# Reordering of attention, router and normalisation work across four of the five engines of the batch loop, with matching changes to the tail ring and to buffer aliases

A Trainium2 kernel in raw Bass, reviewed for correctness before it was run.

## The reference

~~~python
import numpy as np
import jax
import jax.numpy as jnp
def _softmax(x, axis=-1):
    return jax.nn.softmax(x, axis=axis)
def _gelu(x):
    return jax.nn.gelu(x, approximate=True)
def _silu(x):
    return jax.nn.silu(x)
def _sigmoid(x):
    return jax.nn.sigmoid(x)
def _layernorm(x, axis=-1, eps=1e-05):
    m = jnp.mean(x, axis=axis, keepdims=True)
    v = jnp.var(x, axis=axis, keepdims=True)
    return (x - m) / jnp.sqrt(v + eps)
def _scatter_add(tgt, idx, src, axis=0):
    return tgt.at[idx].add(src)
def _segment_sum(src, seg, n):
    return jax.ops.segment_sum(src, seg, n)
kernel_name = 'mk_adaln_d1_jaxref_r8_cdbb3a'
def setup_inputs(seed: int=0):
    np.random.seed(seed)
    _w = jnp.asarray
    def _L0_attn_setup():
        import jax, jax.numpy as jnp
        import numpy as np
        B, S, HID, QK, H = (2, 256, 256, 256, 16)
        DK, DV = (QK // H, HID // H)
        EPS = 1e-05
        key = jax.random.key(seed)
        ks = jax.random.split(key, 8)
        sd = 1.0 / np.sqrt(HID)
        inp = {'x': jax.random.normal(ks[0], (B, S, HID), jnp.float32), 'wq': jax.random.normal(ks[1], (HID, QK), jnp.float32) * sd, 'bq': jnp.zeros((QK,), jnp.float32), 'wk': jax.random.normal(ks[2], (HID, QK), jnp.float32) * sd, 'bk': jnp.zeros((QK,), jnp.float32), 'wv': jax.random.normal(ks[3], (HID, HID), jnp.float32) * sd, 'bv': jnp.zeros((HID,), jnp.float32), 'wg': jax.random.normal(ks[4], (HID, HID), jnp.float32) * sd, 'bg': jnp.zeros((HID,), jnp.float32), 'wo': jax.random.normal(ks[5], (HID, HID), jnp.float32) * sd, 'bo': jnp.zeros((HID,), jnp.float32), 'gn_w': jnp.ones((HID,), jnp.float32), 'gn_b': jnp.zeros((HID,), jnp.float32), 'gamma': 1.0 - jnp.exp(jnp.linspace(-np.log(32.0), -np.log(512.0), H)).astype(jnp.float32)}
        return inp
    _L0_attn_in = _L0_attn_setup()
    def _L0_ffn_setup():
        import jax, jax.numpy as jnp
        import numpy as np
        NUM_EXPERTS = 8
        TOP_K = 2
        EMB = 256
        MLP = 512
        B, S = (4, 128)
        key = jax.random.key(seed)
        ks = jax.random.split(key, 5)
        scale_x = 1.0
        return {'x': jax.random.normal(ks[0], (B, S, EMB), dtype=jnp.float32), 'gate_kernel': jax.random.normal(ks[1], (EMB, NUM_EXPERTS), dtype=jnp.float32) / np.sqrt(EMB), 'w0_kernel': jax.random.normal(ks[2], (NUM_EXPERTS, EMB, MLP), dtype=jnp.float32) / np.sqrt(EMB), 'w1_kernel': jax.random.normal(ks[3], (NUM_EXPERTS, EMB, MLP), dtype=jnp.float32) / np.sqrt(EMB), 'wo_kernel': jax.random.normal(ks[4], (NUM_EXPERTS, MLP, EMB), dtype=jnp.float32) / np.sqrt(MLP)}
    _L0_ffn_in = _L0_ffn_setup()
    _L0_c = _w((lambda *s: np.random.randn(*s).astype(np.float32) * 0.05)(4, 256))
    _L0_wmod = _w((lambda *s: np.random.randn(*s).astype(np.float32) * 0.05)(256, 6 * 256) * 256 ** (-0.5))
    _d = {'L0_attn_x': _L0_attn_in['x'], 'L0_attn_wq': _L0_attn_in['wq'], 'L0_attn_bq': _L0_attn_in['bq'], 'L0_attn_wk': _L0_attn_in['wk'], 'L0_attn_bk': _L0_attn_in['bk'], 'L0_attn_wv': _L0_attn_in['wv'], 'L0_attn_bv': _L0_attn_in['bv'], 'L0_attn_wg': _L0_attn_in['wg'], 'L0_attn_bg': _L0_attn_in['bg'], 'L0_attn_wo': _L0_attn_in['wo'], 'L0_attn_bo': _L0_attn_in['bo'], 'L0_attn_gn_w': _L0_attn_in['gn_w'], 'L0_attn_gn_b': _L0_attn_in['gn_b'], 'L0_attn_gamma': _L0_attn_in['gamma'], 'L0_ffn_gate_kernel': _L0_ffn_in['gate_kernel'], 'L0_ffn_w0_kernel': _L0_ffn_in['w0_kernel'], 'L0_ffn_w1_kernel': _L0_ffn_in['w1_kernel'], 'L0_ffn_wo_kernel': _L0_ffn_in['wo_kernel'], 'L0_c': _L0_c, 'L0_wmod': _L0_wmod}
    _x0 = _d['L0_attn_x']
    _d['L0_attn_x'] = jax.random.normal(jax.random.fold_in(jax.random.key(seed), 1), (4, 512, 256), dtype=_x0.dtype)
    del _x0
    return _d
def reference(L0_attn_x, L0_attn_wq, L0_attn_bq, L0_attn_wk, L0_attn_bk, L0_attn_wv, L0_attn_bv, L0_attn_wg, L0_attn_bg, L0_attn_wo, L0_attn_bo, L0_attn_gn_w, L0_attn_gn_b, L0_attn_gamma, L0_ffn_gate_kernel, L0_ffn_w0_kernel, L0_ffn_w1_kernel, L0_ffn_wo_kernel, L0_c, L0_wmod):
    def _L0_attn_ref(x, wq, bq, wk, bk, wv, bv, wg, bg, wo, bo, gn_w, gn_b, gamma):
        import jax, jax.numpy as jnp
        import numpy as np
        B, S, HID, QK, H = (2, 256, 256, 256, 16)
        DK, DV = (QK // H, HID // H)
        EPS = 1e-05
        b, s, hid = x.shape
        h = gamma.shape[0]
        dk = wq.shape[1] // h
        dv = hid // h
        q = (x @ wq + bq).reshape(b, s, h, dk).transpose(0, 2, 1, 3)
        k = (x @ wk + bk).reshape(b, s, h, dk).transpose(0, 2, 1, 3)
        v = (x @ wv + bv).reshape(b, s, h, dv).transpose(0, 2, 1, 3)
        idx = jnp.arange(s)
        diff = idx[:, None] - idx[None, :]
        expn = jnp.maximum(diff, 0).astype(x.dtype)
        dmask = jnp.where(diff >= 0, gamma[:, None, None] ** expn, 0.0)
        scores = jnp.einsum('bhnd,bhmd->bhnm', q, k) * dmask
        ret = jnp.einsum('bhnm,bhmv->bhnv', scores, v)
        mean = ret.mean(axis=(2, 3), keepdims=True)
        var = ((ret - mean) ** 2).mean(axis=(2, 3), keepdims=True)
        norm = (ret - mean) * jax.lax.rsqrt(var + EPS)
        norm = norm * gn_w.reshape(h, dv)[None, :, None, :] + gn_b.reshape(h, dv)[None, :, None, :]
        ro = norm.transpose(0, 2, 1, 3).reshape(b, s, hid)
        gate = jax.nn.silu(x @ wg + bg)
        out = gate * ro @ wo + bo
        return out
    def _L0_ffn_ref(x, gate_kernel, w0_kernel, w1_kernel, wo_kernel):
        import jax, jax.numpy as jnp
        import numpy as np
        NUM_EXPERTS = 8
        TOP_K = 2
        EMB = 256
        MLP = 512
        B, S = (4, 128)
        gate_logits = jnp.einsum('bsd,de->bse', x, gate_kernel)
        top_k_weights, top_k_indices = jax.lax.top_k(gate_logits, TOP_K)
        top_k_weights = jax.nn.softmax(top_k_weights.astype(jnp.float32), axis=-1).astype(x.dtype)
        one_hot = jax.nn.one_hot(top_k_indices, NUM_EXPERTS, dtype=x.dtype)
        combine = jnp.einsum('bsk,bske->bse', top_k_weights, one_hot)
        h0 = jnp.einsum('bsd,edm->bsem', x, w0_kernel)
        h1 = jnp.einsum('bsd,edm->bsem', x, w1_kernel)
        inter = jax.nn.silu(h0) * h1
        out = jnp.einsum('bse,bsem,emd->bsd', combine, inter, wo_kernel)
        return out
    x = L0_attn_x
    mod = (_silu(L0_c) @ L0_wmod).reshape(L0_c.shape[0], 6, 1, -1)
    sa, ca, ga, sb, cb, gb = (mod[:, 0], mod[:, 1], mod[:, 2], mod[:, 3], mod[:, 4], mod[:, 5])
    ga = (2 * (ga >= 0) - 1) * jnp.maximum(jnp.abs(ga), 0.25)
    gb = (2 * (gb >= 0) - 1) * jnp.maximum(jnp.abs(gb), 0.25)
    h = _layernorm(x, axis=-1) * (1 + ca) + sa
    x = x + ga * _L0_attn_ref(h, L0_attn_wq, L0_attn_bq, L0_attn_wk, L0_attn_bk, L0_attn_wv, L0_attn_bv, L0_attn_wg, L0_attn_bg, L0_attn_wo, L0_attn_bo, L0_attn_gn_w, L0_attn_gn_b, L0_attn_gamma)
    h = _layernorm(x, axis=-1) * (1 + cb) + sb
    x = x + gb * _L0_ffn_ref(h, L0_ffn_gate_kernel, L0_ffn_w0_kernel, L0_ffn_w1_kernel, L0_ffn_wo_kernel)
    return x
_drawn_inputs = setup_inputs
def setup_inputs(seed=0):
    import zlib
    import numpy as np
    out = dict(_drawn_inputs(seed))
    spreads = {'L0_attn_bq': (0.0, 0.45),
     'L0_attn_bk': (0.0, 0.39),
     'L0_attn_bv': (0.0, 0.381),
     'L0_attn_bg': (0.0, 0.438),
     'L0_attn_bo': (0.0, 0.286),
     'L0_attn_gn_w': (1.0, 0.2),
     'L0_attn_gn_b': (0.0, 0.416)}
    factors = {}
    for name, (base, spread) in spreads.items():
        noise = np.random.default_rng([zlib.crc32(name.encode()), seed]).standard_normal(out[name].shape)
        drawn = base * np.exp(spread * noise) if base else spread * noise
        out[name] = jnp.asarray(drawn.astype(out[name].dtype))
    for name, factor in factors.items():
        out[name] = (out[name] * factor).astype(out[name].dtype)
    return out
~~~

## The kernel before

This version passed the check below.

Parts that the change does not touch are left out, as marked.

~~~python
from contextlib import ExitStack
import concourse.bass as bass
from concourse import mybir
F32 = mybir.dt.float32
F32R = mybir.dt.float32r
I32 = mybir.dt.int32
U32 = mybir.dt.uint32
ALU = mybir.AluOpType
ACT = mybir.ActivationFunctionType
AX = mybir.AxisListType
P = 128
B, S, D = 4, 512, 256
H, DH = 16, 16
FT = D // P
HPT = H // FT
NC = S // P
NTOK = B * S
E, F = 8, 512
KF = F // P
TOPK = 2
EPS = 1e-5
COMB, TOK, GB, ROW = D, D + E, D + E + 1, D + E + 1 + D
META = ROW - D
REGION = NTOK + P
PAD_ROW = E * REGION
N_TILES = (NTOK * TOPK + E * (P - 1)) // P
EARLY = 9
assert EARLY <= -(-((B - 2) * S * TOPK - E * (P - 1)) // P)
WE = FT * F * 2 + KF * D
CH = 64
NCH = S // CH
PAIRS = 4
SETS = 2
def front_items():
    per_batch = [("hT0", "act"), ("hT1", "act"), ("q0", "act"), ("q1", "act"), ("k0", "act"), ("k1", "act"),
                 ("v01", "dve"), ("kd01", "dve"), ("kd23", "dve"), ("v23", "dve"), ("g0", "act"), ("g1", "act")]
    per_batch += [(f"s{u}{j}", "dve") for u in range(SETS) for j in range(PAIRS)]
    g1 = ("g1", "act")
    last = [x for x in per_batch if x != g1] + [g1]
    return [(b, n, w) for b in range(B) for n, w in (last if b == B - 1 else per_batch)]
def tail_items():
    items = []
    for b in range(B + 1):
        if b >= 2:
            items.append((b - 2, "rank", "dve"))
        if b >= 1:
            items += [(b - 1, n, "dve") for n in ("gn", "wo01", "wo23")]
        if b == B - 1:
            items.append((b, "counts", "dve"))
        if b < B:
            items += [(b, "stE", "dve"), (b, "stO", "dve")]
        if b == B - 1:
            items += [(b, "firsts", "dve"), (b, "fold", "dve")]
        if b >= 1:
            items += [(b - 1, "h2T0", "act"), (b - 1, "h2T1", "act"), (b - 1, "logits", "dve")]
    return items + [(B - 1, "rank", "dve")]
LATER = ("h2T0", "h2T1", "logits", "rank")
class Ring:
    def __init__(self, items, banks, full, drained):
        self.place = {(b, n): i for i, (b, n, _) in enumerate(items)}
        self.who = [w for _, _, w in items]
        self.banks, self.full, self.drained = banks, full, drained
    def bank(self, b, name):
        return self.banks[self.place[b, name] % len(self.banks)]
    def filled(self, b, name):
        return self.place[b, name] + 1
    def drain_of(self, i):
        w = self.who[i]
        return self.drained[w], self.who[:i + 1].count(w)
    def drains(self, b, name):
        return self.drain_of(self.place[b, name])
    def free(self, b, name, back=None):
        i = self.place[b, name] - (back or len(self.banks))
        return self.drain_of(i) if i >= 0 else None
def adaln_block(nc, x, wq, bq, wk, bk, wv, bv, wg, bg, wo, bo, gn_w, gn_b, gamma,
                gate_k, w0, w1, wo_e, c, wmod, out):
    ctx = ExitStack()
    with ctx:
        offset = {}
        def sb(name, shape, dt=F32):
            offset[name] = nc.sbuf_base
            return ctx.enter_context(nc.sbuf_tensor(name, shape, dt))
        def sem(name):
            return ctx.enter_context(nc.semaphore(name))
        ctx.enter_context(nc.allow_non_contiguous_dma(reason="small vectors"))
        routed = nc.dram_tensor("routed", [PAD_ROW + P, ROW], F32, kind="Internal").ap()
        gb_dram = nc.dram_tensor("gb_dram", [B, D], F32, kind="Internal").ap()
        gsc_dram = nc.dram_tensor("gsc_dram", [B, 3 * D], F32, kind="Internal").ap()
# ... lines 89 to 115 left out
        hT = sb("hT", [P, FT, S])
        parts = sb("parts", [P, FT, S])
        stm, state = (parts[:, u, 0:FT * 2 * DH * (NCH - 1)]
                      .rearrange("p (f d c) -> p f d c", f=FT, c=NCH - 1) for u in range(2))
        qT = parts
        kT, qd = sb("kT", [P, FT, S]), sb("qd", [P, FT, S])
        qeo = sb("qeo", [P, FT, NCH, 2, CH])
        vx = sb("vx", [P, NC, 2 * D])
        kd = xn
        z = sb("z", [P, FT, S])
        sm = sb("sm", [P, SETS, PAIRS, 2, FT, 2, CH])
        smf = sm[:, :, :, :, :, :, :].rearrange("p u j t f q n -> p u (j t f q n)")
        ro = smf[:, 0, FT * S:2 * FT * S].rearrange("p (f n) -> p f n", f=FT)
        th = smf[:, 1, 0:FT * S].rearrange("p (f n) -> p f n", f=FT)
        gst, gmv, gav, gd, gd2, gve, grs, gA, gt, gB = (
            sb("gst", [P, FT, 2, 6]), sb("gmv", [P, FT, 2]), sb("gav", [P, FT, 2]), sb("gd", [P, FT]),
            sb("gd2", [P, FT]), sb("gve", [P, FT]), sb("grs", [P, FT]), sb("gA", [P, FT]),
            sb("gt", [P, FT]), sb("gB", [P, FT]))
        st2, mv2 = sb("st2", [P, NC, 6]), sb("mv2", [P, NC, 2])
        ve2, nm2, rs2, nmr2 = (sb(n, [P, NC]) for n in ("ve2", "nm2", "rs2", "nmr2"))
        h2 = sb("h2", [P, NC, ROW])
        h2T = [hT, hT, qd, hT]
        st1 = st2
        wob = sb("wob", [P, FT, D])
        tmpl = z[:, :, :].rearrange("p k n -> p (k n)")[:, 0:ROW]
        modrow, msgn, mmag = (we[:, E - 2, u * D:(u + 1) * D] for u in range(3))
        siluT = we[:, E - 2, 3 * D:3 * D + FT * 32].rearrange("p (k b) -> p k b", k=FT)
        zeros, idch = h2[:, 0, 0:CH], h2[:, 1, 0:CH]
        c_s, c_t = kT[0:B, 0, 0:D], kT[0:B, 1, 0:D]
        vrow = kT[:, 0, D:D + P]
        lg, mx, ix = sb("lg", [P, NC, E]), sb("mx", [P, NC, 8]), sb("ix", [P, NC, 8], U32)
        ixf, oh, msk, cmb = (sb("ixf", [P, NC, 2]), sb("oh", [P, 2, NC, E]), sb("msk", [P, NC, E]),
                             sb("cmb", [P, 2, NC, E]))
        vd, vt, pk = sb("vd", [P, NC]), sb("vt", [P, NC]), sb("pk", [P, 2, NC])
# ... lines 150 to 178 left out
        ps = [ctx.enter_context(nc.psum_tensor(f"ps{i}", [P, 512], F32)) for i in range(8)]
# ... lines 180 to 214 left out
        VECS, CONSTS = 16 * 5, 12
        SCATTERS = 16 * TOPK * NC
# ... lines 217 to 221 left out
        def run_steps(eng, step, first=0):
            loops = (N_TILES - 1 - EARLY) // 4
            for i in range(first, EARLY):
                step(i, i)
            eng.wait_ge(tab_ready, 4)
            with eng.Fori(0, loops) as j:
                loop_loads[0] = 2 * j
# ... lines 229 to 265 left out
        def _(sp):
# ... lines 267 to 277 left out
            sp.dma_start(wmod_s[:, :, 2 * D:6 * D], wmod_v[:, :, 2 * D:6 * D]).then_inc(wmod_late, 16)
            sp.dma_start(wg_s[:, :, :], wk_v(wg)).then_inc(wg_in, 16)
            for b in range(1, B):
                load_x(b)
# ... lines 282 to 303 left out
            for b in range(B):
                p = b - 1
                sp.wait_ge(front.full, front.filled(b, "q0"))
                if b == B - 1:
                    sp.wait_ge(gb_out, 16)
                load_expert(2 * b)
                sp.wait_ge(front.full, front.filled(b, "k0"))
                load_expert(2 * b + 1)
                if p >= 0:
# ... lines 313 to 320 left out
            def load_rows(i, s):
                r = sp.value_load(table(i)[0:1, 0, bass.ds(i, 1)], min_val=0, max_val=PAD_ROW)
                sp.wait_ge(row_used, i + 1)
                sp.dma_start(rows[s % 2], routed[bass.ds(r, P), :]).then_inc(row_in[s % 2], 16)
            sp.wait_ge(tab_ready, 2)
            sp.wait_ge(scattered, SCATTERS * (B - 2))
            for i in range(EARLY):
# ... lines 328 to 335 left out
                if i == 7:
# ... lines 337 to 339 left out
                    for e in range(E):
                        r = sp.value_load(padi[0:1, e:e + 1], min_val=0, max_val=PAD_ROW - P)
                        sp.dma_start(routed[bass.ds(r, P), :], tmpl).then_inc(pad_out, 16)
            sp.wait_ge(tab_ready, 4)
            sp.wait_ge(tmpl_out, 16)
            sp.wait_ge(pad_out, 16 * E)
# ... lines 346 to 357 left out
        def _(pool):
# ... lines 359 to 396 left out
            def group_power(b):
                wait(pool, tail.drains(b, "gn"))
                g.tensor_tensor(grs[:, :], gve[:, :], mhalf[:, 0:FT], ALU.pow).then_inc(grstd, 1)
            def decay_q(b, ft):
                if b == 0 and ft == 0:
                    pool.wait_ge(setup_done, 1)
                pool.wait_ge(qt_ready, FT * b + ft + 1)
                g.tensor_tensor(qd[:, ft, :].rearrange("p (c n) -> p c n", c=NCH),
                                qT[:, ft, :].rearrange("p (c n) -> p c n", c=NCH),
                                qdec[:, ft, 0:CH].unsqueeze(1).broadcast_to([P, NCH, CH]),
                                ALU.mult).then_inc(qd_ready, 1)
            def modulate(b):
                hv = h2[:, :, 0:D]
                pool.wait_ge(sbcb_in, 16 * (b + 1))
                pool.wait_ge(tail.full, tail.filled(b, "h2T1"))
                g.tensor_tensor(hv, hv, sbcb[:, D:2 * D].unsqueeze(1).broadcast_to([P, NC, D]),
                                ALU.mult).then_inc(h2m_ready, 1)
# ... lines 414 to 416 left out
            def scale_wo(b):
                if b:
                    pool.wait_ge(tail.full, tail.filled(b - 1, "wo23"))
                pool.wait_ge(ga_in[b % 2], 16 * (b // 2 + 1))
                g.tensor_tensor(wob[:, :, :], wo_s[:, :, :], ga_bc[:, b % 2:b % 2 + 1, :].broadcast_to([P, FT, D]),
# ... lines 422 to 433 left out
                if 0 in tiles:
                    settle(pool, [(idx_ready, b + 1), (row_ready, b + 1), (gb_rows, 16 * NC * (b + 1)),
                                  (h2_ready, b + 1)], pool_passed)
                for t in tiles:
                    for k in range(TOPK):
                        g.indirect_dma_start(routed, bass.IndirectOffsetOnAxis(ap=idx[:, k, t:t + 1], axis=0),
                                             h2[:, t, :], None).then_inc(scattered, 16)
            pool.sem_inc(added_ok, 4)
            pool.wait_ge(const_ready, CONSTS)
            first_scale(0)
            for b in range(B):
                p = b - 1
                if p >= 0:
                    group_power(p)
                decay_q(b, 0)
                decay_q(b, 1)
                if p >= 1:
                    scatter(p - 1, range(NC))
                if p >= 0:
                    second_scale(p)
                if b == 0:
                    for later in range(1, B):
                        first_scale(later)
                    pool.wait_ge(wo_in, 16 * 2)
                scale_wo(b)
                add_bias(b)
                if p >= 0:
                    modulate(p)
# ... lines 462 to 484 left out
            for i in range(EARLY):
# ... lines 486 to 490 left out
                if i == EARLY - 4:
                    pool.wait_ge(tab_ready, 4)
            pool.wait_ge(x2_last, 16)
            loops = (N_TILES - 3 - EARLY) // 4
# ... lines 495 to 500 left out
        def _(act):
            a = nc.scalar
            act.wait_ge(c_in, 16)
            a.activation(c_t, c_s, ACT.Tanh, scale=0.5).then_inc(tanh_c, 1)
            act.dma_start(gam_bc[:, :], gamma.partition_broadcast(P)).then_inc(gam_in, 16)
            for u, d in enumerate((bq, bk, bg, gn_w, gn_b)):
                act.dma_start(vrow[FT * u:FT * u + FT, :], d.rearrange("(k p) -> k p", p=P)).then_inc(vec_in, 16)
            act.dma_start(bv_bc[:, :], bv.partition_broadcast(P)).then_inc(bv_in, 16)
            def normed(b):
                act.wait_ge(shift1, b + 1)
                if b:
                    act.wait_ge(tail.full, tail.filled(b - 1, "stO"))
                for t in range(NC):
                    i = NC * b + t
                    a.activation(xn[:, t, :], tile_of_x(i), ACT.Identity, scale=rs1[:, i:i + 1],
                                 bias=nmr1[:, i:i + 1]).then_inc(xn_ready, 1)
            def features(b):
                for ft in range(FT):
                    act.wait_ge(front.full, front.filled(b, f"hT{ft}"))
                    a.activation(hT[:, ft, :], front.bank(b, f"hT{ft}")[:, :], ACT.Identity,
                                 scale=ca1T[:, ft, b:b + 1], bias=saT[:, ft, b:b + 1])\
                        .then_inc(front.drained["act"], 1)
            def queries(b):
                for ft in range(FT):
                    act.wait_ge(front.full, front.filled(b, f"q{ft}"))
                    src = front.bank(b, f"q{ft}")[:, :]
                    a.activation(qT[:, ft, :], src, ACT.Identity, bias=bq_s[:, ft:ft + 1]).then_inc(qt_ready, 1)
                    for q in range(2):
                        last = a.activation(qeo[:, ft, :, q, :], src.rearrange("p (c n) -> p c n", c=NCH),
                                            ACT.Identity, scale=par[:, q:q + 1], bias=bqp[:, q, ft:ft + 1])
                    last.then_inc(front.drained["act"], 1)
            def keys(b, ft):
                act.wait_ge(front.full, front.filled(b, f"k{ft}"))
                a.activation(kT[:, ft, :], front.bank(b, f"k{ft}")[:, :], ACT.Identity,
                             bias=bk_s[:, ft:ft + 1]).then_inc(front.drained["act"], 1)
            def gate(b, ft):
                act.wait_ge(front.full, front.filled(b, f"g{ft}"))
                a.activation(z[:, ft, :], front.bank(b, f"g{ft}")[:, :], ACT.Identity,
                             bias=bg_s[:, ft:ft + 1]).then_inc(z_ready, 1)
                a.activation(th[:, ft, :], front.bank(b, f"g{ft}")[:, :], ACT.Tanh, scale=0.5,
                             bias=bgh_s[:, ft:ft + 1]).then_inc(z_ready, 1)
                act.wait_ge(z_ready, 2 * (FT * b + ft + 1))
                act.sem_inc(front.drained["act"], 1)
            def group_normed(b):
                act.wait_ge(gn_ab, b + 1)
                for ft in range(FT):
                    for r in range(2):
                        a.activation(ro[:, ft, :].rearrange("p (t r n) -> p t r n", r=2, n=CH)[:, :, r, :],
                                     ret_of(r, ft), ACT.Identity, scale=gA[:, ft:ft + 1],
                                     bias=gB[:, ft:ft + 1]).then_inc(ro_ready, 1)
            def h2_features(b, tiles=range(FT)):
                for ft in tiles:
                    act.wait_ge(tail.full, tail.filled(b, f"h2T{ft}"))
                    a.activation(h2T[b][:, ft, :], tail_bank(b, f"h2T{ft}")[:, :], ACT.Identity,
                                 scale=cb1T[:, ft, b:b + 1], bias=sbT[:, ft, b:b + 1]).then_inc(tail.drained["act"], 1)
            def second_normed(b):
                act.wait_ge(shift2, b + 1)
                if b:
                    act.wait_ge(scattered, SCATTERS * b)
                for t in range(NC):
                    a.activation(h2[:, t, 0:D], tile_of_x(NC * b + t), ACT.Identity, scale=rs2[:, t:t + 1],
                                 bias=nmr2[:, t:t + 1]).then_inc(h2n_ready, 1)
            def top_tanh(b):
                act.wait_ge(vd_ready, b + 1)
                a.activation(vt[:, :], vd[:, :], ACT.Tanh, scale=0.5).then_inc(vt_ready, 1)
            normed(0)
            act.dma_start(bo_bc[:, :], bo.partition_broadcast(P)).then_inc(bo_in, 16)
            act.wait_ge(modT_ready, 2)
            features(0)
            act.wait_ge(par_ready, 3)
            for b in range(B):
                p, final = b - 1, b == B - 1
                queries(b)
                if b == 0:
                    a.mul(bgh_s[:, :], bg_s, 0.5).then_inc(bgh_ready, 1)
                    act.wait_ge(bgh_ready, 1)
                keys(b, 0)
                keys(b, 1)
                if p >= 0:
                    group_normed(p)
                    act.wait_ge(prod_ready, FT * p + FT)
                gate(b, 0)
                if not final:
                    gate(b, 1)
                if p >= 0:
                    second_normed(p)
                if not final:
                    normed(b + 1)
                if p >= 0:
                    if p == 0:
                        act.wait_ge(mod2_ready, 2)
                    h2_features(p)
                    top_tanh(p)
                if not final:
                    features(b + 1)
            b = B - 1
            gate(b, 1)
            act.sem_inc(it_act, 1)
            def turn_back(i, s):
                act.wait_ge(it_full, i + 3)
                act.wait_ge(dn_full, i + 1)
                a.copy(eit[s % 2], ps[5][:, :].rearrange("p (k n) -> p k n", k=KF)).then_inc(it_act, 1)
            def tanh_part(i, s):
                act.wait_ge(up0_full, i + 1)
                act.wait_ge(in_done, 2 * i + 2)
                a.activation(eth[s % 2], up_ps[s % 2][0][:, :], ACT.Tanh, scale=0.5).then_inc(th_done, 1)
            def weights_hi(i, s, which):
                if isinstance(i, int) and i == EARLY:
                    act.wait_ge(tab_ready, 4)
                    act.wait_ge(we_in, 16 * 3 * E)
                e = act.value_load(table(i)[0:1, 1, bass.ds(i, 1)], min_val=0, max_val=E - 1)
# ... lines 612 to 634 left out
        def _(dve):
# ... lines 636 to 661 left out
            def norm_moments(chain, st, mv, ve, nm, ready):
# ... lines 663 to 667 left out
                v.tensor_scalar(ve, mv[:, :, 1], EPS, None, ALU.add).then_inc(ready, 1)
            def first_stats(b):
                dve.wait_ge(x_in[b], 16)
                for t in range(NC):
# ... lines 672 to 695 left out
            for q in range(2):
                v.tensor_scalar(bqp[:, q, :], bq_s, par[:, q:q + 1], None, ALU.mult).then_inc(par_ready, 1)
            decay_masks(range(HPT, H))
            setup.link(v.tensor_tensor(gsel[:, :, :], gam_bc[:, :].rearrange("p (f j) -> p f j", j=HPT),
# ... lines 700 to 808 left out
            def group_variance(b):
                dve.wait_ge(tail.full, tail.filled(b, "gn"))
                v.scalar_tensor_tensor(out=gve[:, :], in0=tail.bank(b, "gn")[:, 8:8 + FT], scalar=EPS,
                                       in1=gav[:, :, 1], op0=ALU.add, op1=ALU.add).then_inc(tail.drained["dve"], 1)
            def group_scale(b):
                dve.wait_ge(grstd, b + 1)
# ... lines 815 to 825 left out
            def attention_out(b):
                dve.wait_ge(x1_ready, b + 1)
                for n, t0 in (("wo01", 0), ("wo23", 2)):
                    dve.wait_ge(tail.full, tail.filled(b, n))
                    att = tail.bank(b, n)[:, :].rearrange("p (t d) -> p t d", t=2)
                    xv = xs[:, NC * b + t0:NC * b + t0 + 2, :]
                    v.tensor_tensor(xv, xv, att, ALU.add).then_inc(tail.drained["dve"], 1)
                    wait(dve, tail.drains(b, n))
                    for t in range(t0, t0 + 2):
                        tl.inc(v.bn_stats(st2[:, t, :], tile_of_x(NC * b + t)))
                norm_moments(tl, st2, mv2, ve2[:, :], nm2[:, :], ve2_ready)
            def take_logits(b):
                dve.wait_ge(tail.full, tail.filled(b, "logits"))
                v.tensor_copy(lg[:, :, :], tail_bank(b, "logits")[:, 0:NC * E].rearrange("p (t e) -> p t e", e=E))\
                    .then_inc(tail.drained["dve"], 1)
            def choose_top(b):
                wait(dve, tail.drains(b, "logits"))
                for t in range(NC):
                    tl.inc(v.max(mx[:, t, :], lg[:, t, :]))
                tl.wait()
                v.tensor_tensor(vd[:, :], mx[:, :, 0], mx[:, :, 1], ALU.subtract).then_inc(vd_ready, 1)
            def choose_places(b):
                for t in range(NC):
                    tl.inc(v.max_index(ix[:, t, :], mx[:, t, :], lg[:, t, :]))
# ... lines 850 to 855 left out
                v.tensor_tensor(msk[:, :, :], oh[:, 0, :, :], oh[:, 1, :, :], ALU.add).then_inc(msk_ready, 1)
            def choose_weights(b):
                tl.inc(v.tensor_copy(h2[:, :, TOK:TOK + 1].rearrange("p t a -> p (t a)").bitcast(I32),
                                     tokid[:, NC * b:NC * b + NC]))
# ... lines 860 to 869 left out
            def places(b):
                dve.wait_ge(tail.full, tail.filled(b, "rank"))
                rk = tail_bank(b, "rank")
                for t in range(NC):
                    tl.link(v.tensor_tensor(carry[:, t + 1, :], carry[:, t, :],
                                            rk[:, 64 + E * t:64 + E * t + E], ALU.add))
                v.tensor_tensor(pos[:, :, :], rk[:, 0:NC * E].rearrange("p (t e) -> p t e", e=E),
                                carry[:, 0:NC, :], ALU.add).then_inc(tail.drained["dve"], 1)
            def rows_of_tokens(b):
                wait(dve, tail.drains(b, "rank"))
                dve.wait_ge(row_ready, b + 1)
                tl.link(v.tensor_tensor(pos[:, :, :], pos[:, :, :], ebase[:, :].unsqueeze(1).broadcast_to([P, NC, E]), ALU.add))
# ... lines 882 to 896 left out
            def table_full(rnd, n, name):
                if rnd:
                    dve.wait_ge(table_pe, n)
                else:
                    dve.wait_ge(tail.full, tail.filled(B - 1, name))
            def tiles_before(rnd):
                table_full(rnd, 1, "counts")
# ... lines 904 to 906 left out
                else:
                    ins.then_inc(tail.drained["dve"], 1)
                    wait(dve, tail.drains(B - 1, "counts"))
                tb.link(v.tensor_scalar(cnti[:, :], cnti[:, :], 7, None, ALU.logical_shift_right))
                tb.link(v.tensor_copy(tlf[:, :], cnti[:, :]))
                v.tensor_tensor(tls[:, :], tlf[:, :], done[:, :], ALU.subtract).then_inc(tls_ready, 1)
            def tile_columns(rnd):
# ... lines 914 to 918 left out
                else:
                    ins.then_inc(tail.drained["dve"], 1)
                    wait(dve, tail.drains(B - 1, "firsts"))
                tb.inc(v.tensor_tensor(enc[:, :], stc[:, :], tls[:, :], ALU.add))
                tb.link(v.scalar_tensor_tensor(out=bas[:, :], in0=stc[:, :], scalar=float(-P), in1=base0[:, :],
# ... lines 924 to 936 left out
            def table_rows(rnd):
# ... lines 938 to 942 left out
                v.tensor_scalar(tabi[rnd][:, 0, lo:hi], src[0:1, 128 + lo:128 + hi], float(PAD_ROW), None,
                                ALU.add).then_inc(tab_ready, 1)
                ins = v.tensor_copy(tabi[rnd][:, 1, lo:hi], src[0:1, 128 + N_TILES + lo:128 + N_TILES + hi])
                if rnd:
                    ins.then_inc(tab_ready, 1)
                else:
                    ins.then_inc(tail.drained["dve"], 1)
                    wait(dve, tail.drains(B - 1, "fold"))
                    dve.sem_inc(tab_ready, 1)
                dve.wait_ge(tab_ready, 2 * rnd + 2)
            for b in range(B):
                p, last = b - 1, b == B - 1
                if p >= 0:
                    group_stats(p)
                    group_center(p)
                    if p >= 1:
                        places(p - 1)
                    group_variance(p)
                    if p >= 1:
                        rows_of_tokens(p - 1)
                    if last:
                        tiles_of_experts(0)
                    group_scale(p)
                if b == 0:
                    modulation_rows()
                    dve.wait_ge(bv_in, 16)
                rows_v(b, "v01", 0)
                if p >= 0:
                    gated(p)
                rows_k(b)
                rows_v(b, "v23", 2)
                fr.wait()
                if p >= 0:
                    attention_out(p)
                if last:
                    tiles_before(0)
                if b == 0:
                    modulation_columns()
                    first_stats(1)
                states(b)
                if last:
                    tile_columns(0)
                if b == 0:
                    first_stats(2)
                gates(b, 0)
                masks(b, 0)
                if last:
                    table_rows(0)
                else:
                    gates(b, 1)
                if b == 0:
                    first_stats(3)
                masks(b, 1)
                if p >= 0:
                    take_logits(p)
                    choose_top(p)
                    choose_places(p)
                    choose_weights(p)
            def take_rows(i, s):
                dve.wait_ge(rt_full, i + 1)
                turned = ps[4][:, 0:D].rearrange("p (k n) -> p k n", k=FT)
                if early(i):
                    v.tensor_copy(rT[s % 2], turned).then_inc(rt_dve, 1)
                else:
                    v.tensor_copy(rT_hi[s % 2], turned).then_inc(rt_hi, 1)
                    dve.wait_ge(rt_hi, i + (1 - EARLY))
# ... lines 1009 to 1083 left out
        def _(pe):
# ... lines 1085 to 1091 left out
            pe.wait_ge(wmod_in, 16)
            def mod_columns(bank, u, at):
                for m in range(FT):
                    for k in range(FT):
# ... lines 1096 to 1102 left out
            tr(ps[7][:, 0:5 * FT], vrow[0:5 * FT, :], ident[0:5 * FT, 0:5 * FT]).then_inc(setup_pe, 1)
            def turn_x(b):
                for ft in range(FT):
                    n = f"hT{ft}"
# ... lines 1107 to 1111 left out
                    last.then_inc(front.full, 1)
            def project(b, w, s, ft):
                n = f"{w}{ft}"
                wait(pe, front.free(b, n))
# ... lines 1116 to 1118 left out
                last.then_inc(front.full, 1)
            def rows_k(b):
                wait(pe, front.drains(b, "k1"))
                for n, c0 in (("kd01", 0), ("kd23", 2)):
                    wait(pe, front.free(b, n))
# ... lines 1124 to 1127 left out
                    last.then_inc(front.full, 1)
            def rows_v(b, n, t0):
                wait(pe, front.free(b, n))
                for t in range(2):
# ... lines 1132 to 1134 left out
                last.then_inc(front.full, 1)
            def state_parts(b):
                wait(pe, front.drains(b, "kd23"))
                wait(pe, front.drains(b, "v23"))
                for n in ("stE", "stO"):
                    wait(pe, tail_free(b, n))
# ... lines 1141 to 1166 left out
            def from_states(b):
# ... lines 1168 to 1174 left out
                for c in range(1, NCH):
                    r, t = c % 2, c // 2
                    for ft in range(FT):
                        for j in range(PAIRS):
                            at = (ft * NC + t) * CH
                            mm(ret[r][32 * j:32 * j + 32, at:at + CH], state[32 * j:32 * j + 32, ft, :, c - 1],
                               qd[32 * j:32 * j + 32, ft, c * CH:(c + 1) * CH], start=c < 3 and ft == 0, stop=False,
                               skip_group_check=True)
            def values(b, u):
                wait(pe, front.drains(b, f"s{u}{PAIRS - 1}"))
                for t in range(2):
                    for i in range(FT):
# ... lines 1187 to 1198 left out
            def average(b):
                pe.wait_ge(gn_stat, b + 1)
                wait(pe, tail_free(b, "gn"))
                mm(tail.bank(b, "gn")[:, 0:2 * FT], blkavg[:, :], gmv[:, :, :].rearrange("p k m -> p (k m)"),
                   start=True, stop=True).then_inc(gn_full, 1)
            def average_dev(b):
                pe.wait_ge(gn_dev, b + 1)
                mm(tail.bank(b, "gn")[:, 8:8 + FT], blkavg[:, :], gd2[:, :], start=True, stop=True)\
# ... lines 1207 to 1217 left out
            def turn_h2(b, tiles=range(FT)):
                pe.wait_ge(h2n_ready, NC * b + NC)
                for ft in tiles:
# ... lines 1221 to 1224 left out
                    last.then_inc(tail.full, 1)
            def router(b):
                wait(pe, tail_free(b, "logits"))
                wait(pe, tail.drains(b, "h2T1"))
                for t in range(NC):
                    for k in range(FT):
# ... lines 1231 to 1233 left out
            def rank(b):
# ... lines 1235 to 1238 left out
                mm(tail_bank(b, "rank")[:, 64:64 + NC * E], ones[:, :], mv, start=True, stop=True).then_inc(tail.full, 1)
            def counts(rnd):
                if rnd:
                    pe.wait_ge(pad_ready, 1)
                    dst, full = table_ps(1, "counts"), table_pe
                else:
                    pe.wait_ge(pad_early, 1)
                    wait(pe, tail_free(B - 1, "counts"))
                    dst, full = table_ps(0, "counts"), tail.full
                rows_so_far = carry[:, 0, :] if rnd else carry_early[:, :]
                mm(dst[0:E, 0:1], rows_so_far, ident[:, 0:1], start=True, stop=True).then_inc(full, 1)
            def firsts(rnd):
                pe.wait_ge(tls_ready, 2 * rnd + 1)
                if rnd:
                    dst, full = table_ps(1, "firsts"), table_pe
                else:
                    wait(pe, tail_free(B - 1, "firsts"))
                    dst, full = table_ps(0, "firsts"), tail.full
                mm(dst[0:E, 1:2], tri[0:E, 0:E], tls[:, :], start=True, stop=True).then_inc(full, 1)
            def fold(rnd):
                pe.wait_ge(tls_ready, 2 * rnd + 2)
                if rnd:
                    dst, full = table_ps(1, "fold"), table_pe
                else:
                    wait(pe, tail_free(B - 1, "fold"))
                    dst, full = table_ps(0, "fold"), tail.full
                mm(dst[0:1, 128:128 + 2 * N_TILES], ones[0:E, 0:1], tab[:, :, :].rearrange("e a n -> e (a n)"),
                   start=True, stop=True).then_inc(full, 1)
            def turn_rows(i, s):
                pe.wait_ge(row_in[s % 2], 16 * row_loads(i, s))
                if not (isinstance(i, int) and i < 1):
# ... lines 1270 to 1275 left out
                for k in range(FT):
                    for m in range(4):
                        last = mm(ret[0][32 * m:32 * m + 32, 0:D], siluT[:, k, :],
                                  wmod_s[:, k, 2 * D + m * D:2 * D + (m + 1) * D],
                                  start=k == 0, stop=k == FT - 1, skip_group_check=True)
                last.then_inc(setup_pe, 1)
            turn_x(0)
            pe.wait_ge(w_in, 16 * 3)
            for b in range(B):
                p, final = b - 1, b == B - 1
                wait(pe, front.drains(b, "hT1"))
                project(b, "q", wq_s, 0)
                if b == 0:
                    pe.wait_ge(modT_ready, 2)
                    pe.wait_ge(vec_ready, 1)
                project(b, "q", wq_s, 1)
                if p >= 1:
                    rank(p - 1)
                if p >= 0:
                    average(p)
                project(b, "k", wk_s, 0)
                if p >= 0:
                    average_dev(p)
                project(b, "k", wk_s, 1)
                if b == 0:
                    mod_rows()
                rows_v(b, "v01", 0)
                rows_k(b)
                rows_v(b, "v23", 2)
                if b == 0:
                    mod_columns(ret[1], 0, 3)
                    mod_columns(ret[1], 1, 4).then_inc(setup_pe, 1)
                    pe.wait_ge(wg_in, 16)
                project(b, "g", wg_s, 0)
                if p >= 0:
                    out_rows(p)
                if final:
                    counts(0)
                if b == 0:
                    pe.wait_ge(setup_done, 1)
                    pe.wait_ge(wo_in, 16 * 2)
                if not final:
                    project(b, "g", wg_s, 1)
                state_parts(b)
                scores(b, 0, range(PAIRS))
                if final:
                    firsts(0)
                from_states(b)
                if final:
                    fold(0)
                scores(b, 1, (0, 1))
                scores(b, 1, (2, 3))
                if p >= 0:
                    turn_h2(p)
                values(b, 0)
                if p >= 0:
                    router(p)
                if not final:
                    turn_x(b + 1)
                else:
                    pe.wait_ge(tab_ready, 2)
                    wait(pe, front.drains(b, f"s1{PAIRS - 1}"))
                    turn_rows(0, 0)
                values(b, 1)
            def weights(e, o, n):
                return we[:, bass.ds(e, 1), o:o + n].rearrange("p a n -> p (a n)")
            def up_early(i, s, e, which, done):
                for k in range(FT):
                    last = mm(up_ps[s % 2][which][:, :], rT[s % 2][:, k, :],
                              weights(e, (which * FT + k) * F, F), start=k == 0, stop=k == FT - 1)
                last.then_inc(done, 1)
            def up(i, s, which, done):
                dst = up_ps[s % 2][which][:, :]
                pe.wait_ge(w_hi_ready[which], i + (1 - EARLY))
                for k in range(FT):
                    mm(dst, rT_hi[s % 2][:, k, :], w_hi[which][:, k * F:(k + 1) * F], start=k == 0, stop=False)
# ... lines 1352 to 1410 left out
            def banks_drained():
                wait(pe, front.drains(b, "g1"))
            pe_step(1, 1, between=banks_drained, before_down=lambda: wait(pe, tail.drains(b, "wo23")))
            pe_step(2, 2)
            pe_step(3, 3, between=lambda: turn_h2(b, [0]), before_second=lambda: turn_h2(b, [1]),
# ... lines 1416 to 1421 left out
_INS = ["attn_x", "attn_wq", "attn_bq", "attn_wk", "attn_bk", "attn_wv", "attn_bv", "attn_wg", "attn_bg", "attn_wo",
        "attn_bo", "attn_gn_w", "attn_gn_b", "attn_gamma", "ffn_gate_kernel", "ffn_w0_kernel", "ffn_w1_kernel",
        "ffn_wo_kernel", "c", "wmod"]
def kernel(**inputs):
# ... lines 1426 to 1431 left out
    for name in _INS:
        a = _np.ascontiguousarray(inputs[f"L0_{name}"])
        arrays[f"in_{name}_dram"] = a
        args.append(nc.dram_tensor(f"in_{name}_dram", a.shape, _mybir.dt.from_np(a.dtype), kind="ExternalInput").ap())
    o = nc.dram_tensor("out_0_dram", [NTOK + P, D], F32, kind="ExternalOutput").ap()
# ... lines 1437 to 1440 left out
~~~

## The change

The change deepens the software pipeline over batches. The value matmuls and the router of the previous batches move to after the first query projection of the next batch, and next-batch layer norm and features run ahead of second-norm work. `tail_items` is reordered to follow the new PE and DVE order. Because `hT` now holds the next batch's features earlier, `h2T` for batches 0 and 1 moves to `qd`. `ro` moves to the upper half of mask set 1. The aim is to fill PE stalls on masks, group norm and top-k.

~~~diff
--- before.py
+++ after.py
@@ -43,15 +43,15 @@
     for b in range(B + 1):
         if b >= 2:
             items.append((b - 2, "rank", "dve"))
         if b >= 1:
-            items += [(b - 1, n, "dve") for n in ("gn", "wo01", "wo23")]
-        if b == B - 1:
-            items.append((b, "counts", "dve"))
+            items.append((b - 1, "gn", "dve"))
         if b < B:
             items += [(b, "stE", "dve"), (b, "stO", "dve")]
+        if b >= 1:
+            items += [(b - 1, n, "dve") for n in ("wo01", "wo23")]
         if b == B - 1:
-            items += [(b, "firsts", "dve"), (b, "fold", "dve")]
+            items += [(b, n, "dve") for n in ("counts", "firsts", "fold")]
         if b >= 1:
             items += [(b - 1, "h2T0", "act"), (b - 1, "h2T1", "act"), (b - 1, "logits", "dve")]
     return items + [(B - 1, "rank", "dve")]
 LATER = ("h2T0", "h2T1", "logits", "rank")
@@ -124,18 +124,18 @@
         kd = xn
         z = sb("z", [P, FT, S])
         sm = sb("sm", [P, SETS, PAIRS, 2, FT, 2, CH])
         smf = sm[:, :, :, :, :, :, :].rearrange("p u j t f q n -> p u (j t f q n)")
-        ro = smf[:, 0, FT * S:2 * FT * S].rearrange("p (f n) -> p f n", f=FT)
+        ro = smf[:, 1, FT * S:2 * FT * S].rearrange("p (f n) -> p f n", f=FT)
         th = smf[:, 1, 0:FT * S].rearrange("p (f n) -> p f n", f=FT)
         gst, gmv, gav, gd, gd2, gve, grs, gA, gt, gB = (
             sb("gst", [P, FT, 2, 6]), sb("gmv", [P, FT, 2]), sb("gav", [P, FT, 2]), sb("gd", [P, FT]),
             sb("gd2", [P, FT]), sb("gve", [P, FT]), sb("grs", [P, FT]), sb("gA", [P, FT]),
             sb("gt", [P, FT]), sb("gB", [P, FT]))
         st2, mv2 = sb("st2", [P, NC, 6]), sb("mv2", [P, NC, 2])
         ve2, nm2, rs2, nmr2 = (sb(n, [P, NC]) for n in ("ve2", "nm2", "rs2", "nmr2"))
         h2 = sb("h2", [P, NC, ROW])
-        h2T = [hT, hT, qd, hT]
+        h2T = [qd, qd, qd, hT]
         st1 = st2
         wob = sb("wob", [P, FT, D])
         tmpl = z[:, :, :].rearrange("p k n -> p (k n)")[:, 0:ROW]
         modrow, msgn, mmag = (we[:, E - 2, u * D:(u + 1) * D] for u in range(3))
@@ -442,12 +442,12 @@
             pool.wait_ge(const_ready, CONSTS)
             first_scale(0)
             for b in range(B):
                 p = b - 1
-                if p >= 0:
-                    group_power(p)
                 decay_q(b, 0)
                 decay_q(b, 1)
+                if p >= 0:
+                    group_power(p)
                 if p >= 1:
                     scatter(p - 1, range(NC))
                 if p >= 0:
                     second_scale(p)
@@ -519,17 +519,16 @@
                     act.wait_ge(front.full, front.filled(b, f"hT{ft}"))
                     a.activation(hT[:, ft, :], front.bank(b, f"hT{ft}")[:, :], ACT.Identity,
                                  scale=ca1T[:, ft, b:b + 1], bias=saT[:, ft, b:b + 1])\
                         .then_inc(front.drained["act"], 1)
-            def queries(b):
-                for ft in range(FT):
-                    act.wait_ge(front.full, front.filled(b, f"q{ft}"))
-                    src = front.bank(b, f"q{ft}")[:, :]
-                    a.activation(qT[:, ft, :], src, ACT.Identity, bias=bq_s[:, ft:ft + 1]).then_inc(qt_ready, 1)
-                    for q in range(2):
-                        last = a.activation(qeo[:, ft, :, q, :], src.rearrange("p (c n) -> p c n", c=NCH),
-                                            ACT.Identity, scale=par[:, q:q + 1], bias=bqp[:, q, ft:ft + 1])
-                    last.then_inc(front.drained["act"], 1)
+            def queries(b, ft):
+                act.wait_ge(front.full, front.filled(b, f"q{ft}"))
+                src = front.bank(b, f"q{ft}")[:, :]
+                a.activation(qT[:, ft, :], src, ACT.Identity, bias=bq_s[:, ft:ft + 1]).then_inc(qt_ready, 1)
+                for q in range(2):
+                    last = a.activation(qeo[:, ft, :, q, :], src.rearrange("p (c n) -> p c n", c=NCH),
+                                        ACT.Identity, scale=par[:, q:q + 1], bias=bqp[:, q, ft:ft + 1])
+                last.then_inc(front.drained["act"], 1)
             def keys(b, ft):
                 act.wait_ge(front.full, front.filled(b, f"k{ft}"))
                 a.activation(kT[:, ft, :], front.bank(b, f"k{ft}")[:, :], ACT.Identity,
                              bias=bk_s[:, ft:ft + 1]).then_inc(front.drained["act"], 1)
@@ -569,9 +568,12 @@
             features(0)
             act.wait_ge(par_ready, 3)
             for b in range(B):
                 p, final = b - 1, b == B - 1
-                queries(b)
+                queries(b, 0)
+                if p >= 1:
+                    top_tanh(p - 1)
+                queries(b, 1)
                 if b == 0:
                     a.mul(bgh_s[:, :], bg_s, 0.5).then_inc(bgh_ready, 1)
                     act.wait_ge(bgh_ready, 1)
                 keys(b, 0)
@@ -580,20 +582,20 @@
                     group_normed(p)
                     act.wait_ge(prod_ready, FT * p + FT)
                 gate(b, 0)
                 if not final:
+                    normed(b + 1)
                     gate(b, 1)
                 if p >= 0:
                     second_normed(p)
                 if not final:
-                    normed(b + 1)
+                    features(b + 1)
                 if p >= 0:
                     if p == 0:
                         act.wait_ge(mod2_ready, 2)
                     h2_features(p)
-                    top_tanh(p)
-                if not final:
-                    features(b + 1)
+                    if final:
+                        top_tanh(p)
             b = B - 1
             gate(b, 1)
             act.sem_inc(it_act, 1)
             def turn_back(i, s):
@@ -951,50 +953,54 @@
                     dve.sem_inc(tab_ready, 1)
                 dve.wait_ge(tab_ready, 2 * rnd + 2)
             for b in range(B):
                 p, last = b - 1, b == B - 1
+                if p >= 1:
+                    take_logits(p - 1)
+                    choose_top(p - 1)
+                    choose_places(p - 1)
+                    choose_weights(p - 1)
                 if p >= 0:
                     group_stats(p)
-                    group_center(p)
                     if p >= 1:
                         places(p - 1)
-                    group_variance(p)
+                    group_center(p)
                     if p >= 1:
                         rows_of_tokens(p - 1)
                     if last:
                         tiles_of_experts(0)
+                    group_variance(p)
                     group_scale(p)
                 if b == 0:
                     modulation_rows()
                     dve.wait_ge(bv_in, 16)
                 rows_v(b, "v01", 0)
-                if p >= 0:
-                    gated(p)
                 rows_k(b)
                 rows_v(b, "v23", 2)
+                if p >= 0:
+                    gated(p)
                 fr.wait()
-                if p >= 0:
-                    attention_out(p)
-                if last:
-                    tiles_before(0)
                 if b == 0:
                     modulation_columns()
                     first_stats(1)
                 states(b)
-                if last:
-                    tile_columns(0)
                 if b == 0:
                     first_stats(2)
                 gates(b, 0)
+                if p >= 0:
+                    attention_out(p)
+                if last:
+                    tiles_before(0)
                 masks(b, 0)
                 if last:
+                    tile_columns(0)
                     table_rows(0)
                 else:
                     gates(b, 1)
                 if b == 0:
                     first_stats(3)
                 masks(b, 1)
-                if p >= 0:
+                if last:
                     take_logits(p)
                     choose_top(p)
                     choose_places(p)
                     choose_weights(p)
@@ -1284,60 +1290,64 @@
             for b in range(B):
                 p, final = b - 1, b == B - 1
                 wait(pe, front.drains(b, "hT1"))
                 project(b, "q", wq_s, 0)
+                if p >= 1:
+                    router(p - 1)
+                if p >= 0:
+                    values(p, 0)
                 if b == 0:
                     pe.wait_ge(modT_ready, 2)
                     pe.wait_ge(vec_ready, 1)
                 project(b, "q", wq_s, 1)
+                project(b, "k", wk_s, 0)
                 if p >= 1:
                     rank(p - 1)
                 if p >= 0:
+                    values(p, 1)
+                project(b, "k", wk_s, 1)
+                if p >= 0:
                     average(p)
-                project(b, "k", wk_s, 0)
-                if p >= 0:
-                    average_dev(p)
-                project(b, "k", wk_s, 1)
                 if b == 0:
                     mod_rows()
                 rows_v(b, "v01", 0)
+                if p >= 0:
+                    average_dev(p)
                 rows_k(b)
                 rows_v(b, "v23", 2)
                 if b == 0:
                     mod_columns(ret[1], 0, 3)
                     mod_columns(ret[1], 1, 4).then_inc(setup_pe, 1)
                     pe.wait_ge(wg_in, 16)
                 project(b, "g", wg_s, 0)
+                if b == 0:
+                    pe.wait_ge(setup_done, 1)
+                    pe.wait_ge(wo_in, 16 * 2)
+                state_parts(b)
+                if not final:
+                    project(b, "g", wg_s, 1)
                 if p >= 0:
                     out_rows(p)
                 if final:
                     counts(0)
-                if b == 0:
-                    pe.wait_ge(setup_done, 1)
-                    pe.wait_ge(wo_in, 16 * 2)
-                if not final:
-                    project(b, "g", wg_s, 1)
-                state_parts(b)
                 scores(b, 0, range(PAIRS))
                 if final:
                     firsts(0)
                 from_states(b)
                 if final:
                     fold(0)
                 scores(b, 1, (0, 1))
                 scores(b, 1, (2, 3))
-                if p >= 0:
-                    turn_h2(p)
-                values(b, 0)
-                if p >= 0:
-                    router(p)
                 if not final:
                     turn_x(b + 1)
-                else:
-                    pe.wait_ge(tab_ready, 2)
-                    wait(pe, front.drains(b, f"s1{PAIRS - 1}"))
-                    turn_rows(0, 0)
-                values(b, 1)
+                if p >= 0:
+                    turn_h2(p)
+            values(B - 1, 0)
+            router(B - 2)
+            pe.wait_ge(tab_ready, 2)
+            wait(pe, front.drains(B - 1, f"s1{PAIRS - 1}"))
+            turn_rows(0, 0)
+            values(B - 1, 1)
             def weights(e, o, n):
                 return we[:, bass.ds(e, 1), o:o + n].rearrange("p a n -> p (a n)")
             def up_early(i, s, e, which, done):
                 for k in range(FT):
~~~

## The check

The check is the build for the chip, then a run in the instruction-level simulator with its race detector on. The run must end, and the outputs must be finite and agree with the reference within bounds. The ways it can end:

A. it passes
B. a data race: two accesses to the same memory (SBUF, PSUM or DRAM) that nothing orders, a PSUM bank conflict among them
C. a semaphore race: a wait that different increments can meet, or an increment or clear that is not ordered with a wait and can change what the wait sees
D. deadlock or hang: instructions wait on each other for ever, whether the build finds the cycle, the simulator stops, or the run times out
E. NaN or inf turns up in an output or on the way
F. wrong values: finite, but they differ from the reference by more than the check allows
G. a read of memory that was never written or still holds another tile's data, or an access out of bounds
H. the build refuses the kernel: no space, an operand or instruction that the hardware rules do not allow, or a check of the builder such as low-precision accumulation
I. the chip stops the program with an error

## The review, before the run

**Tail ring order.** The new items run stE0, stO0, gn0, stE1, stO1, wo01_0, wo23_0, h2T0_0, h2T1_0, logits_0, rank_0, gn_1 and so on.
- PE emits `average`, `state_parts`, `out_rows`, `turn_h2`, then in the next trip `router(p - 1)` and `rank(p - 1)`. This matches.
- DVE drains gn, stE/stO, wo01/wo23, then logits, rank, gn. This matches.
- In the last trip counts, firsts and fold follow wo23_2 on both engines, before h2T_2. Counted drains therefore stay valid.

**Front ring.** ACT drains q0, q1, k0, k1, g0, g1, then the next hT0 and hT1. The DVE and PE orders are unchanged. g1 of batch 3 stays last.

**Deadlock.**
- `top_tanh(p - 1)` between the two `queries` needs `router(p - 1)`. That needs only q0 and `h2_features(p - 1)`, both earlier.
- `group_power(p)` after `decay_q` needs q1, which follows the router. No cycle results.
- `normed(b + 1)` before `gate(b, 1)` waits for stO(b). PE issues `state_parts(b)` before `project(b, "g", wg_s, 1)`, so this is safe.
- `second_normed(p)` waits for `scattered`. `scatter(p - 1)` needs `rows_of_tokens(p - 1)`, which is early in the same DVE trip.

**`sm`, `ro`, `th`.** Each set has 2048 elements. `th` uses 0:1024 of set 1 and `ro` uses 1024:2048, so they are disjoint.
- `group_normed(p)` writes `ro` after `gn_ab`, which follows `values(p, 1)`.
- `masks(b, 1)` comes after `attention_out(p)`, which waits for wo23, so `out_rows(p)` has finished.
- `gate(b, 0)` follows g0, which PE issues after `values(p, 1)`.
- Later expert-phase aliases of set 1 are not shown and remain a small risk.

**`vx`, `kd`/`xn`, `ret`.** v01(b) is filled after `values(p, 1)`, so `rows_v` cannot overwrite live values. `normed(b + 1)` waits for stO(b). `out_rows(p)` still precedes `from_states(b)`.

**`qd`, the place that deserves least trust.** The line is now `h2T = [qd, qd, qd, hT]`. Before, batches 0 and 1 used `hT`. The overwrite by `features(b + 1)` came after `top_tanh(p)`, which waits for `vd_ready` and so for the logits. That wait fenced the router's reads.

The order for b = 2, p = 1 is now:
- PE finishes q0(2), increments `front.full`, and only then runs `router(0)`. The router waits for h2T1_0 to drain and takes both halves of `h2T[0]`, which is `qd`, as an operand.
- ACT runs `queries(2, 0)` as soon as q0(2) is full. Its first activation does `.then_inc(qt_ready, 1)`, giving 5.
- Pool's `decay_q(2, 0)` does `pool.wait_ge(qt_ready, FT * b + ft + 1)`, that is 5, and writes `qd[:, 0, :]`.

Nothing in that path has seen `router(0)`. ACT knows PE only up to q0(2). Pool's last visible PE wait is `modulate(0)` on h2T1_0 being filled, which precedes the router. The fence `top_tanh(0)` sits between `queries(2, 0)` and `queries(2, 1)`. It therefore protects only `decay_q(2, 1)` and `qd[:, 1, :]`.

Both the router and the qT activation become ready at about the moment `h2_features(0)` ends. The same pair repeats at b = 3 with `router(1)` and `qt_ready` 7. Batch 2 does not have this pair, because no `decay_q` follows it.

The architecture overview of the Trainium skill states that engines run independently and are ordered only by semaphores. This is therefore an unordered PE read against a Pool write in SBUF. Pool may in practice be delayed by `modulate`, so values may still come out right. An ordering-based detector should report it all the same.

**Other `qd` uses.** `h2_features(p)` writes after `turn_h2(p)`, which PE issues after `from_states(b)`. That is safe.

**Numerics, shapes and build.** No arithmetic, dtype or operand shape changes, and no allocation is added.

Chances: A 0.13, B 0.72, C 0.02, D 0.05, E 0.01, F 0.04, G 0.02, H 0.005, I 0.005.

Forecast: B.

## The result

The version failed with a data race.

~~~text
RaceCondition: Single-core race (core 0)
WRITE(qd) without proper synchronization with prior op READ(qd) which is PE instruction #608, but this WRITE is only synchronized with PE instructions through #607.
Prior Instruction I-3851 :  PE Matmult wait:S[tail_act]>=2 out=[dt.float32@ps7_set:[[512, 128], [1, 8]]] in=[dt.float32@gate_s_set:[[16, 128], [1, 8]], dt.float32@qd_set:[[1024, 128], [1, 128]]] start_tensor_calc=True stop_tensor_calc=False tile_size=(128, 128) tile_position=(0, 0) 
Current Instruction I-612 :  PL TensorTensor wait:S[qt_ready]>=5 out=[dt.float32@qd_set:[[1024, 128], [1, 512]]] in=[dt.float32@parts_set:[[1024, 128], [1, 512]], dt.float32@qdec_set:[[130, 128], [0, 8], [1, 64]]] op=AluOpType.mult  update:S[qd_ready]++1
~~~

## The repair

A later version passed the same check. Against the failing version:

~~~diff
--- before.py
+++ after.py
@@ -35,30 +35,34 @@
     per_batch = [("hT0", "act"), ("hT1", "act"), ("q0", "act"), ("q1", "act"), ("k0", "act"), ("k1", "act"),
                  ("v01", "dve"), ("kd01", "dve"), ("kd23", "dve"), ("v23", "dve"), ("g0", "act"), ("g1", "act")]
     per_batch += [(f"s{u}{j}", "dve") for u in range(SETS) for j in range(PAIRS)]
     g1 = ("g1", "act")
     last = [x for x in per_batch if x != g1] + [g1]
     return [(b, n, w) for b in range(B) for n, w in (last if b == B - 1 else per_batch)]
 def tail_items():
     items = []
     for b in range(B + 1):
+        if 2 <= b < B:
+            items.append((b - 2, "logits", "dve"))
         if b >= 2:
             items.append((b - 2, "rank", "dve"))
         if b >= 1:
             items.append((b - 1, "gn", "dve"))
         if b < B:
             items += [(b, "stE", "dve"), (b, "stO", "dve")]
         if b >= 1:
             items += [(b - 1, n, "dve") for n in ("wo01", "wo23")]
         if b == B - 1:
             items += [(b, n, "dve") for n in ("counts", "firsts", "fold")]
         if b >= 1:
-            items += [(b - 1, "h2T0", "act"), (b - 1, "h2T1", "act"), (b - 1, "logits", "dve")]
+            items += [(b - 1, "h2T0", "act"), (b - 1, "h2T1", "act")]
+        if b >= B - 1:
+            items.append((b - 1, "logits", "dve"))
     return items + [(B - 1, "rank", "dve")]
 LATER = ("h2T0", "h2T1", "logits", "rank")
 class Ring:
     def __init__(self, items, banks, full, drained):
         self.place = {(b, n): i for i, (b, n, _) in enumerate(items)}
         self.who = [w for _, _, w in items]
         self.banks, self.full, self.drained = banks, full, drained
     def bank(self, b, name):
         return self.banks[self.place[b, name] % len(self.banks)]
@@ -394,18 +398,20 @@
                 g.tensor_tensor(rs2[:, :], ve2[:, :], mhalf[:, :], ALU.pow).then_inc(rstd2, 1)
                 pool.wait_ge(rstd2, b + 1)
                 g.tensor_tensor(nmr2[:, :], nm2[:, :], rs2[:, :], ALU.mult).then_inc(shift2, 1)
             def group_power(b):
                 wait(pool, tail.drains(b, "gn"))
                 g.tensor_tensor(grs[:, :], gve[:, :], mhalf[:, 0:FT], ALU.pow).then_inc(grstd, 1)
             def decay_q(b, ft):
                 if b == 0 and ft == 0:
                     pool.wait_ge(setup_done, 1)
+                if b >= 2 and ft == 0:
+                    pool.wait_ge(tail.full, tail.filled(b - 2, "logits"))
                 pool.wait_ge(qt_ready, FT * b + ft + 1)
                 g.tensor_tensor(qd[:, ft, :].rearrange("p (c n) -> p c n", c=NCH),
                                 qT[:, ft, :].rearrange("p (c n) -> p c n", c=NCH),
                                 qdec[:, ft, 0:CH].unsqueeze(1).broadcast_to([P, NCH, CH]),
                                 ALU.mult).then_inc(qd_ready, 1)
             def modulate(b):
                 hv = h2[:, :, 0:D]
                 pool.wait_ge(sbcb_in, 16 * (b + 1))
                 pool.wait_ge(tail.full, tail.filled(b, "h2T1"))
~~~

## Which parts matter

Each of these was run through the same check:

- only the part of the repair at lines 44 to 44 (from `if b >= 2:`) of the failing version: failed with a data race, as before
- only the part of the repair at lines 403 to 403 (from `pool.wait_ge(qt_ready, FT * b + ft + 1)`) of the failing version: passed the check

## Why

**Fault.** The change moves the transposed second-norm features of batches 0 and 1 into the buffer for decayed queries, with `h2T = [qd, qd, qd, hT]`. It also moves the router of batch `p - 1` into the next PE trip, after `project(b, "q", wq_s, 0)`. Pool's next write of `qd` does not wait for that router.

The message identifies the pair.
- The write is a Pool `TensorTensor` with `wait:S[qt_ready]>=5`. `decay_q` waits for `FT * b + ft + 1`, and with `FT` = 2 the value 5 means b = 2, ft = 0.
- The read is a PE matmul on `gate_s_set` and `qd_set` with `wait:S[tail_act]>=2`. ACT's first two drains of the tail ring are h2T0 and h2T1 of batch 0, so this is `router(0)`.

**Order of events in trip 2.**
- ACT ends trip 1 with `features(2)` and then `h2_features(0)`, which fills `qd`.
- PE projects q0 of batch 2, raises `front.full`, and comes to `router(0)`, which waits for h2T1 of batch 0 to drain.
- ACT enters `queries(2, 0)`. Its first activation needs only q0 and raises `qt_ready` to 5.
- Pool then passes its wait and writes `qd[:, 0, :]`.

The chain from Pool back to PE ends at the q0 projection. That fits "only synchronized with PE instructions through #607" against a read at #608.

`top_tanh(0)` does wait, through `vd_ready` and `take_logits`, for the router. ACT issues it after `queries(2, 0)`, so it orders only `decay_q(2, 1)`. By the same lines `router(1)` and `decay_q(3, 0)`, with `qt_ready` 7, are unordered too. The message names one pair, so the run does not confirm that one.

In the version before the change, batches 0 and 1 used `hT`. PE ran `router(p)` before `turn_x(b + 1)`, and `features(b + 1)` waited for that transpose, so the overwrite came after the reads.

**Repair.** The lines that matter are in `decay_q`: for `b >= 2 and ft == 0`, `pool.wait_ge(tail.full, tail.filled(b - 2, "logits"))`. Run alone, they passed.

The counts agree. The list begins stE0, stO0, gn0, stE1, stO1, wo01_0, wo23_0, h2T0_0, h2T1_0, logits_0, so `filled(0, "logits")` is 10. PE reaches 10 when the router of batch 0 has finished, and the Trainium skill page on TensorE says matmuls complete in program order. The wait is therefore a real order between the reads and the write, not a way to quiet the detector.

One wait covers both halves, because Pool issues `decay_q(b, 1)` after `decay_q(b, 0)`. It closes no cycle: `router(0)` needs ACT's drains and a free tail bank, and no Pool work of trip 2.

**What has no part in it.** The edits to `tail_items`, taken together, give the same list as before. The logits entry moves from the end of one trip to the start of the next, and its neighbours h2T1 and rank stay the same. Batches 2 and 3 keep their entry where it was. The part at line 44 alone failed with a data race, as before.

**Not settled.** The trial of that part does not show whether the removal of the old logits entry went with it. The runs also do not show whether the race changed any values.

## On a chip

It can do harm on a chip: if Pool overwrites `qd[:, 0, :]` before `router(0)` has read it, the logits are computed partly from decayed queries and tokens may go to the wrong experts, with no error. This rests on the code and on the Trainium skill's architecture overview, which says that engines run independently and are ordered only by semaphores. Whether real timing opens the window was not run; Pool's earlier `modulate(0)` may often delay the write enough.

## The review in hindsight

The review chose the right letter and named the exact pair: `router(0)` reading `qd` against `decay_q(2, 0)` writing it at `qt_ready` 5. The deciding step was to place the one remaining fence in ACT's program order: "The fence `top_tanh(0)` sits between `queries(2, 0)` and `queries(2, 1)`. It therefore protects only `decay_q(2, 1)` and `qd[:, 1, :]`." The review did not stop at the fact that a wait on the logits existed somewhere. It asked which of the two writes came after that wait.

One account is incomplete. It credits the old safety of `hT` to `top_tanh(p)` ("That wait fenced the router's reads"). The old PE order, `router(p)` before `turn_x(b + 1)`, fenced `features(b + 1)` as well, through `front.full`. That does not touch the forecast.

## What to carry to other kernels

When a tile is given a new alias and its reader moves later in its engine's program, list every later writer of the new buffer and follow each writer's waits back to the reader's engine. Check that the chain reaches an increment that fires when the last read completes, not one made just before it. A fence that falls between two halves of a split loop does not order the first half, so trace each half by itself. Where a completion count for the reader already exists, one wait on it in the writing engine can supply the missing order, as it did here; check that the count includes the last read and that the wait closes no cycle.
